# Four-layer graph neural network with GAT and multi-head attention layers

A Trainium2 kernel in raw Bass, and a series of changes to it. Each change is traced through the code, then its result is given.

The kernel runs four graph layers over a batch, taking two batch items per step as two streams with separate SBUF buffers and four PSUM banks each. Sync loads `x_in[s]` and stores `x_out[s]`, the tensor engine does matmuls and transposes, scalar does exponentials and copies out of PSUM, vector does statistics, masking and normalisation, and gpsimd computes `rstd[s]` and residual sums. A setup part loads weights, builds masks and folds `W1` with `W2` before the step loops of vector and the tensor engine begin. Setup uses plain semaphores; inside the step loops, the ordering between engines, and the waits for a fresh result on the same engine, go through a `Signal`: one semaphore per stream, awaited at `i * per_step + n`. A signal is right only if each step raises it by exactly `per_step`.

## The inputs

The reference program's inputs, by name, type and shape:

~~~text
x: float32 [32, 512, 256]
adj: int32 [512, 512]
L0_gnn_W1: float32 [256, 256]
L0_gnn_W2: float32 [256, 256]
L0_gnn_W3: float32 [256, 256]
L1_gnn_W: float32 [256, 256]
L1_gnn_a: float32 [128]
L2_gnn_Wq: float32 [256, 256]
L2_gnn_bq: float32 [256]
L2_gnn_Wk: float32 [256, 256]
L2_gnn_bk: float32 [256]
L2_gnn_Wv: float32 [256, 256]
L2_gnn_bv: float32 [256]
L2_gnn_Wo: float32 [256, 256]
L2_gnn_bo: float32 [256]
L2_gnn_gamma: float32 [256]
L2_gnn_beta: float32 [256]
L3_gnn_W: float32 [4, 256, 64]
L3_gnn_a: float32 [4, 128]
~~~

## The kernel

This version passes the check below.

~~~python
import concourse.bass as bass
from concourse import mybir
from contextlib import ExitStack
def gnn_stack_kernel(nc, x, adj, W1, W2, W3, gat1_W, gat1_a, Wq, bq, Wk, bk, Wv, bv, Wo, bo,
                     gamma, beta, gat3_W, gat3_a, out):
    f32 = mybir.dt.float32
    i32 = mybir.dt.int32
    ALU = mybir.AluOpType
    ACT = mybir.ActivationFunctionType
    AX = mybir.AxisListType
    P = 128
    B, N, C = x.shape
    NT = N // P
    KT = C // P
    H = gat3_W.shape[0]
    D = C // H
    QE = C + 2 * H
    DV = D + 1
    ST = 2
    STEPS = B // ST
    EPS = 1e-5
    SLOPE = 0.2
    MASKED = -1e30
    LOWEST = -3e38
    QK_SCALE = float(D) ** -0.5
    GAT = {1: 0, 3: 1}
    NORMS = {0: 0, 1: 1, 2: 2, "inner": 3, 3: 4}
    streams = range(ST)
    ctx = ExitStack()
    with ctx:
        def sb(name, shape, dt=f32):
            return ctx.enter_context(nc.sbuf_tensor(name, shape, dt))
        ident = sb("ident", [P, P])
        minus_half = sb("minus_half", [P, NT])
        adjT = sb("adjT", [P, NT, N])
        mask_pos = sb("mask_pos", [P, NT, N])
        mask_nz = sb("mask_nz", [P, NT, N])
        wA = sb("wA", [P, KT, C])
        w3 = sb("w3", [P, KT, C])
        wgat = sb("wgat", [P, 2, KT, QE])
        a_bc = sb("a_bc", [P, 2, H, 2 * D])
        wqkvo = sb("wqkvo", [P, 4, KT, C])
        b_qk = sb("b_qk", [P, 2, KT])
        b_rows = sb("b_rows", [P, 4, C])
        def per_stream(name, shape):
            return [sb(f"{name}{s}", shape) for s in streams]
        x_in = per_stream("x_in", [P, NT, C])
        xc = per_stream("xc", [P, NT, C])
        x_out = per_stream("x_out", [P, NT, C])
        stats = per_stream("stats", [P, NT, 6])
        mv = per_stream("mv", [P, NT, 2])
        rstd = per_stream("rstd", [P, NT])
        hn = per_stream("hn", [P, NT, C])
        hT = per_stream("hT", [P, KT, N])
        qT = per_stream("qT", [P, KT, N])
        kT = per_stream("kT", [P, KT, N])
        vals = per_stream("vals", [P, NT, H * DV])
        qx = per_stream("qx", [P, NT, QE])
        prob = per_stream("prob", [P, 2, NT, N])
        probT = per_stream("probT", [P, 2, NT, N])
        rowmax = per_stream("rowmax", [P, H, NT])
        negmax = per_stream("negmax", [P, H, NT])
        rowsum = per_stream("rowsum", [P, H, NT])
        rinv = per_stream("rinv", [P, H, NT])
        dmax = per_stream("dmax", [H, 1])
        gexp = per_stream("gexp", [P, 3, NT, H])
        gval = per_stream("gval", [P, 3, NT, H])
        adj_i = probT[0][:, 0, :, :].bitcast(i32)
        adj_pos = probT[0][:, 1, :, :]
        w12 = probT[1][:, 0, 0:2, :].rearrange("p a (k c) -> p a k c", k=KT)
        w12T = probT[1][:, 0, 2:4, :].rearrange("p a (k c) -> p a k c", k=KT)
        wa_tmp = probT[1][:, 1, 0:2, :].rearrange("p a (k h d) -> p a k h d", k=KT, h=H)
        row_any = sb("row_any", [P, NT])
        part_any = sb("part_any", [P, 1])
        all_any = sb("all_any", [1, 1])
        minus_one = sb("minus_one", [P, 1])
        ps = [ctx.enter_context(nc.psum_tensor(f"ps{s}", [P, 4, 512], f32)) for s in streams]
        def sem(name):
            return ctx.enter_context(nc.semaphore(name))
        consts_in = sem("consts_in")
        bias_in = sem("bias_in")
        ident_ok = sem("ident_ok")
        masks_ok = sem("masks_ok")
        setup_pe = sem("setup_pe")
        setup_ok = sem("setup_ok")
        wa_ok = sem("wa_ok")
        poison_ok = sem("poison_ok")
        dve_waits = sem("dve_waits")
        pe_waits = sem("pe_waits")
        pool_waits = sem("pool_waits")
        class Signal:
            def __init__(self, name, per_step):
                self.name, self.per_step = name, per_step
                self.sems = [sem(f"{name}{s}") for s in streams]
            def wait(self, eng, s, i, n):
                eng.wait_ge(self.sems[s], i * self.per_step + n)
            def wait_apart(self, eng, s, i, n, waits_done):
                self.wait(eng, s, i, n)
                eng.sem_inc(waits_done, 1)
            def __getitem__(self, s):
                return self.sems[s]
        x_loaded = Signal("x_loaded", 16)
        x_stored = Signal("x_stored", 16)
        out_free = Signal("out_free", 1)
        out_ready = Signal("out_ready", 1)
        x_ready = Signal("x_ready", 2)
        x1_ready = Signal("x1_ready", 1)
        stats_ok = Signal("stats_ok", 5)
        mv_ready = Signal("mv_ready", 5)
        var_eps = Signal("var_eps", 5)
        rstd_ready = Signal("rstd_ready", 5)
        hn_ready = Signal("hn_ready", 4)
        hTp_ready = Signal("hTp_ready", 4)
        hT_ready = Signal("hT_ready", 4)
        uTp_ready = Signal("uTp_ready", 1)
        uT_ready = Signal("uT_ready", 1)
        valp_ready = Signal("valp_ready", 2)
        val_ready = Signal("val_ready", 2)
        e_ready = Signal("e_ready", NT + H * NT)
        masked = Signal("masked", NT + H * NT)
        shift_a = Signal("shift_a", 1)
        shift_ready = Signal("shift_ready", 1 + H)
        lrelu_ready = Signal("lrelu_ready", NT)
        p_ready = Signal("p_ready", NT + H * NT)
        pTp_ready = Signal("pTp_ready", NT + H * NT)
        pT_act = Signal("pT_act", (NT + H * NT) // 2)
        pT_dve = Signal("pT_dve", (NT + H * NT) // 2)
        agg0_ready = Signal("agg0_ready", 1)
        rinv0 = Signal("rinv0", 1)
        agg0_norm = Signal("agg0_norm", 1)
        q_ready = Signal("q_ready", 2)
        qx_ready = Signal("qx_ready", 2)
        dT_ready = Signal("dT_ready", 2)
        dmax_ready = Signal("dmax_ready", 2)
        dmax_bc = Signal("dmax_bc", 2)
        delta_a = Signal("delta_a", 2)
        gexp_ready = Signal("gexp_ready", 2)
        gval_ready = Signal("gval_ready", 2)
        gvals_ready = Signal("gvals_ready", 2)
        r_ready = Signal("r_ready", 2 * H)
        gP_ready = Signal("gP_ready", 2 * H)
        gagg_ready = Signal("gagg_ready", 2 * H)
        grinv = Signal("grinv", 2 * H)
        gnorm = Signal("gnorm", 2 * H)
        zmin_ready = Signal("zmin_ready", 2)
        elu_e = Signal("elu_e", 2)
        elu_r = Signal("elu_r", 2)
        xr_ready = Signal("xr_ready", 2)
        qkp_ready = Signal("qkp_ready", 1)
        qT_ready = Signal("qT_ready", 1)
        kT_ready = Signal("kT_ready", 1)
        agg2_ready = Signal("agg2_ready", H)
        rinv2 = Signal("rinv2", H)
        agg2_norm = Signal("agg2_norm", H)
        oTp_ready = Signal("oTp_ready", 1)
        oT_ready = Signal("oT_ready", 1)
        wop_ready = Signal("wop_ready", 1)
        o_ready = Signal("o_ready", 1)
        on_ready = Signal("on_ready", 1)
        ln_mul = Signal("ln_mul", 1)
        ln_add = Signal("ln_add", 1)
        x_dram = x.rearrange("(i s) (t p) c -> i s p t c", s=ST, p=P)
        out_dram = out.rearrange("(i s) (t p) c -> i s p t c", s=ST, p=P)
        def rows(ap):
            return ap.rearrange("(t p) n -> p t n", p=P)
        CONST_DMAS = [
            (adj_i[:, :, :], rows(adj)),
            (w12[:, 0, :, :], rows(W1)), (w12[:, 1, :, :], rows(W2)), (w3[:, :, :], rows(W3)),
            (wgat[:, 0, :, 0:C], rows(gat1_W)),
            *[(wgat[:, 1, k, 0:C].rearrange("p (h d) -> p h d", h=H),
               gat3_W[:, k * P:(k + 1) * P, :].rearrange("h p d -> p h d")) for k in range(KT)],
            *[(wqkvo[:, n, :, :], rows(w)) for n, w in enumerate((Wq, Wk, Wv, Wo))],
        ]
        BIAS_DMAS = [
            *[(b_qk[:, n, :], b.rearrange("(t p) -> p t", p=P)) for n, b in enumerate((bq, bk))],
            *[(b_rows[:, n, :], b.rearrange("(o c) -> o c", o=1).broadcast_to([P, C]))
              for n, b in enumerate((bv, bo, gamma, beta))],
            *[(a_bc[:, 0, h, :], gat1_a.rearrange("(o c) -> o c", o=1).broadcast_to([P, 2 * D]))
              for h in range(H)],
            *[(a_bc[:, 1, h, :], gat3_a[h:h + 1, :].broadcast_to([P, 2 * D])) for h in range(H)],
        ]
        CONSTS = 16 * len(CONST_DMAS)
        BIASES = 16 * len(BIAS_DMAS)
        def two_banks(s, first):
            return ps[s][:, first:first + 2, :].rearrange("p b (t c) -> p (b t) c", c=C)
        def att(layer, h, t):
            return t if layer == 0 else NT + h * NT + t
        block = ctx.enter_context(nc.Block())
        @block.sync
        def _(sp):
            for dst, src in CONST_DMAS:
                sp.dma_start(dst, src).then_inc(consts_in, 16)
            for s in streams:
                sp.sem_inc(out_free[s], 1)
                sp.dma_start(x_in[s][:, :, :], x_dram[0, s]).then_inc(x_loaded[s], 16)
            with sp.Fori(1, STEPS) as i:
                before = sp.snap(i - 1)
                taken = sp.snap((i - 1) * x_ready.per_step + 1)
                stored = sp.snap(i * 16)
                for s in streams:
                    sp.wait_ge(x_ready[s], taken)
                    sp.dma_start(x_in[s][:, :, :], x_dram[i, s]).then_inc(x_loaded[s], 16)
                for s in streams:
                    sp.wait_ge(out_ready[s], i)
                    sp.dma_start(out_dram[before, s], x_out[s][:, :, :]).then_inc(x_stored[s], 16)
                for s in streams:
                    sp.wait_ge(x_stored[s], stored)
                    sp.sem_inc(out_free[s], 1)
            for s in streams:
                sp.wait_ge(out_ready[s], STEPS)
                sp.dma_start(out_dram[STEPS - 1, s], x_out[s][:, :, :]).then_inc(x_stored[s], 16)
            for s in streams:
                sp.wait_ge(x_stored[s], 16 * STEPS)
        @block.gpsimd
        def _(pool):
            nc.gpsimd.memset(ident[:, :], 0.0).then_inc(ident_ok, 1)
            nc.gpsimd.memset(minus_half[:, :], -0.5).then_inc(ident_ok, 1)
            for dst, src in BIAS_DMAS:
                pool.dma_start(dst, src, allow_slow_non_contiguous=True).then_inc(bias_in, 16)
            pool.wait_ge(ident_ok, 2)
            nc.gpsimd.affine_select(out=ident[:, :], in_=ident[:, :], compare_op=ALU.not_equal,
                                    fill=1.0, base=0, pattern=[[-1, P]],
                                    channel_multiplier=1).then_inc(ident_ok, 1)
            def deviation(i, s, norm):
                n = NORMS[norm]
                mv_ready.wait_apart(pool, s, i, n + 1, pool_waits)
                nc.gpsimd.tensor_scalar(rstd[s][:, :], mv[s][:, :, 1], EPS, None,
                                        ALU.add).then_inc(var_eps[s], 1)
                var_eps.wait(pool, s, i, n + 1)
                nc.gpsimd.tensor_tensor(rstd[s][:, :], rstd[s][:, :], minus_half[:, :],
                                        ALU.pow).then_inc(rstd_ready[s], 1)
            def gat_values(i, s, layer):
                g = GAT[layer]
                gval_ready.wait(pool, s, i, g + 1)
                out = vals[s][:, :, :].rearrange("p t (h e) -> p t h e", h=H)
                for t in range(NT):
                    v = gval[s][:, 0, t, :].unsqueeze(2).broadcast_to([P, H, D])
                    nc.gpsimd.tensor_tensor(
                        out[:, t, :, 0:D], qx[s][:, t, 0:C].rearrange("p (h d) -> p h d", h=H), v,
                        ALU.mult)
                nc.gpsimd.tensor_copy(out[:, :, :, D], gval[s][:, 0, :, :]).then_inc(gvals_ready[s], 1)
            def gat_residual(i, s, layer):
                g = GAT[layer]
                elu_r.wait(pool, s, i, g + 1)
                nc.gpsimd.tensor_tensor(prob[s][:, 0, :, 0:C], prob[s][:, 0, :, 0:C], xc[s][:, :, :],
                                        ALU.add).then_inc(xr_ready[s], 1)
            pool.wait_ge(ident_ok, 3)
            with pool.Fori(0, STEPS) as i:
                for s in streams:
                    deviation(i, s, 0)
                for s in streams:
                    agg0_norm.wait(pool, s, i, 1)
                    nc.gpsimd.tensor_tensor(xc[s][:, :, :], x_in[s][:, :, :], hn[s][:, :, :],
                                            ALU.add).then_inc(x_ready[s], 1)
                for layer in (1, 3):
                    for s in streams:
                        deviation(i, s, layer)
                    for s in streams:
                        gat_values(i, s, layer)
                    for s in streams:
                        gat_residual(i, s, layer)
                    if layer == 3:
                        break
                    for s in streams:
                        deviation(i, s, 2)
                    for s in streams:
                        deviation(i, s, "inner")
                    for s in streams:
                        on_ready.wait(pool, s, i, 1)
                        nc.gpsimd.tensor_tensor(
                            hn[s][:, :, :], hn[s][:, :, :],
                            b_rows[:, 2, :].unsqueeze(1).broadcast_to([P, NT, C]),
                            ALU.mult).then_inc(ln_mul[s], 1)
                        ln_mul.wait(pool, s, i, 1)
                        nc.gpsimd.tensor_tensor(
                            hn[s][:, :, :], hn[s][:, :, :],
                            b_rows[:, 3, :].unsqueeze(1).broadcast_to([P, NT, C]),
                            ALU.add).then_inc(ln_add[s], 1)
                        ln_add.wait(pool, s, i, 1)
                        nc.gpsimd.tensor_tensor(xc[s][:, :, :], xc[s][:, :, :], hn[s][:, :, :],
                                                ALU.add).then_inc(x_ready[s], 1)
        @block.scalar
        def _(act):
            def h_transposed(i, s, layer):
                hTp_ready.wait(act, s, i, layer + 1)
                nc.scalar.activation(hT[s][:, :, :], ps[s][:, 0:2, :], ACT.Relu).then_inc(hT_ready[s], 1)
            def exponentials(i, s, layer, h, t):
                a = att(layer, h, t)
                buf = h % 2
                scale = 1.0 if layer == 0 else QK_SCALE
                if layer == 0:
                    lrelu_ready.wait(act, s, i, t + 1)
                if t == 0:
                    shift_ready.wait(act, s, i, 1 if layer == 0 else h + 2)
                nc.scalar.activation(prob[s][:, buf, t, :], prob[s][:, buf, t, :], ACT.Exp,
                                     bias=negmax[s][:, h, t:t + 1], scale=scale,
                                     accum_out=rowsum[s][:, h, t:t + 1]).then_inc(p_ready[s], 1)
            def weights_out(i, s, layer, h, t):
                a = att(layer, h, t)
                bank = (2 + t) % 4 if layer == 0 else 2
                pTp_ready.wait(act, s, i, a + 1)
                nc.scalar.copy(probT[s][:, 0, :, t * P:(t + 1) * P],
                               ps[s][:, bank, :].rearrange("p (j n) -> p j n", j=NT)).then_inc(pT_act[s], 1)
            def gat(i, layer):
                g = GAT[layer]
                for s in streams:
                    q_ready.wait(act, s, i, g + 1)
                    nc.scalar.copy(qx[s][:, :, :], ps[s][:, :, 0:QE]).then_inc(qx_ready[s], 1)
                for s in streams:
                    gexp_ready.wait(act, s, i, g + 1)
                    for n, scale in enumerate((SLOPE, 1 - SLOPE, 1.0)):
                        last = nc.scalar.activation(gval[s][:, n, :, :], gexp[s][:, n, :, :], ACT.Exp,
                                                    scale=scale)
                    last.then_inc(gval_ready[s], 1)
                for s in streams:
                    gnorm.wait(act, s, i, g * H + H)
                    nc.scalar.activation(prob[s][:, 0, :, 0:C], hn[s][:, :, :],
                                         ACT.Relu).then_inc(elu_r[s], 1)
                    zmin_ready.wait(act, s, i, g + 1)
                    nc.scalar.activation(prob[s][:, 1, :, 0:C], prob[s][:, 1, :, 0:C],
                                         ACT.Exp).then_inc(elu_e[s], 1)
            act.wait_ge(bias_in, BIASES)
            with act.Fori(0, STEPS) as i:
                for s in streams:
                    h_transposed(i, s, 0)
                for s in streams:
                    uTp_ready.wait(act, s, i, 1)
                    nc.scalar.copy(qT[s][:, :, :], ps[s][:, 2:4, :]).then_inc(uT_ready[s], 1)
                for t in range(NT):
                    for s in streams:
                        exponentials(i, s, 0, 0, t)
                for t in range(0, NT, 2):
                    for s in streams:
                        weights_out(i, s, 0, 0, t)
                for s in streams:
                    h_transposed(i, s, 1)
                gat(i, 1)
                for s in streams:
                    h_transposed(i, s, 2)
                for s in streams:
                    qkp_ready.wait(act, s, i, 1)
                    for k in range(KT):
                        last = nc.scalar.activation(qT[s][:, k, :], ps[s][:, k, :], ACT.Identity,
                                                    bias=b_qk[:, 0, k:k + 1])
                    last.then_inc(qT_ready[s], 1)
                for h in range(-1, H):
                    if h >= 0:
                        for t in range(0, NT, 2):
                            for s in streams:
                                weights_out(i, s, 2, h, t)
                    if h + 1 < H:
                        for t in range(NT):
                            for s in streams:
                                exponentials(i, s, 2, h + 1, t)
                for s in streams:
                    oTp_ready.wait(act, s, i, 1)
                    nc.scalar.copy(qT[s][:, :, :], ps[s][:, 0:2, :]).then_inc(oT_ready[s], 1)
                for s in streams:
                    h_transposed(i, s, 3)
                gat(i, 3)
        @block.vector
        def _(dve):
            dve.wait_ge(consts_in, CONSTS)
            nc.vector.tensor_scalar(adj_pos[:, :, :], adj_i[:, :, :], 0, None, ALU.is_gt).then_inc(masks_ok, 1)
            nc.vector.tensor_scalar(mask_pos[:, :, :], adj_i[:, :, :], 0, MASKED, ALU.is_le, ALU.mult)
            nc.vector.tensor_scalar(mask_nz[:, :, :], adj_i[:, :, :], 0, MASKED, ALU.is_equal,
                                    ALU.mult).then_inc(masks_ok, 1)
            dve.wait_ge(bias_in, BIASES)
            n = 0
            for g in range(2):
                for side in range(2):
                    for k in range(KT):
                        if g:
                            dve.wait_ge(wa_ok, n - 4 + 1)
                        nc.vector.tensor_tensor(
                            wa_tmp[:, side, k, :, :],
                            wgat[:, g, k, 0:C].rearrange("p (h d) -> p h d", h=H),
                            a_bc[:, g, :, side * D:(side + 1) * D], ALU.mult).then_inc(wa_ok, 1)
                        n += 1
                        dve.wait_ge(wa_ok, n)
                        nc.vector.reduce_sum(wgat[:, g, k, C + side * H:C + (side + 1) * H],
                                             wa_tmp[:, side, k, :, :], AX.X).then_inc(wa_ok, 1)
                        n += 1
            dve.wait_ge(masks_ok, 2)
            nc.vector.reduce_max(row_any[:, :], mask_nz[:, :, :], AX.X).then_inc(poison_ok, 1)
            dve.wait_ge(poison_ok, 1)
            nc.vector.tensor_reduce(part_any[:, :], row_any[:, :], AX.X, ALU.min).then_inc(poison_ok, 1)
            dve.wait_ge(setup_pe, 1)
            nc.vector.tensor_copy(w12T[:, :, :, :].rearrange("p a k c -> p (a k) c"),
                                  ps[1][:, :, 0:C]).then_inc(setup_ok, 1)
            dve.wait_ge(setup_pe, 2)
            nc.vector.tensor_copy(adjT[:, :, :], ps[0][:, :, :]).then_inc(setup_ok, 1)
            dve.wait_ge(setup_pe, 3)
            nc.vector.tensor_copy(wA[:, :, :], ps[1][:, 0:KT, 0:C]).then_inc(setup_ok, 1)
            dve.wait_ge(setup_pe, 4)
            nc.vector.tensor_reduce(all_any[:, :], ps[0][0:1, 0, 0:P], AX.X, ALU.min).then_inc(setup_ok, 1)
            dve.wait_ge(setup_pe, 5)
            nc.vector.tensor_scalar(minus_one[:, :], ps[0][:, 1, 0:1], 1e30, 0.0, ALU.mult,
                                    ALU.mult).then_inc(poison_ok, 1)
            dve.wait_ge(poison_ok, 3)
            nc.vector.tensor_scalar(minus_one[:, :], minus_one[:, :], -1.0, None,
                                    ALU.add).then_inc(setup_ok, 1)
            dve.wait_ge(setup_ok, 5)
            def statistics(i, s, norm, rows_of):
                n = NORMS[norm]
                for t in range(NT):
                    last = nc.vector.bn_stats(stats[s][:, t, :], rows_of[:, t, :])
                last.then_inc(stats_ok[s], 1)
                stats_ok.wait_apart(dve, s, i, n + 1, dve_waits)
                for t in range(NT):
                    last = nc.vector.bn_aggr(mv[s][:, t, :], stats[s][:, t, :])
                last.then_inc(mv_ready[s], 1)
            def normalised(i, s, norm, rows_of, ready):
                rstd_ready.wait(dve, s, i, NORMS[norm] + 1)
                for t in range(NT):
                    last = nc.vector.tensor_scalar(hn[s][:, t, :], rows_of[:, t, :], mv[s][:, t, 0:1],
                                                   rstd[s][:, t:t + 1], ALU.subtract, ALU.mult)
                last.then_inc(ready[s], 1)
            def norm_layer(i, layer):
                for s in streams:
                    if layer == 0:
                        x_loaded.wait(dve, s, i, 16)
                    else:
                        x_wait(i, s, layer)
                    statistics(i, s, layer, x_in[s] if layer == 0 else xc[s])
                for s in streams:
                    normalised(i, s, layer, x_in[s] if layer == 0 else xc[s], hn_ready)
            def x_wait(i, s, layer):
                x_ready_by = {1: (x_ready, 1), 2: (x1_ready, 1), 3: (x_ready, 2)}
                signal, n = x_ready_by[layer]
                signal.wait(dve, s, i, n)
            def masked_max(i, s, layer, h, t):
                a = att(layer, h, t)
                buf = h % 2
                bank = (2 + t) % 4 if layer == 0 else t % 2
                mask = mask_pos if layer == 0 else mask_nz
                e_ready.wait_apart(dve, s, i, a + 1, dve_waits)
                nc.vector.tensor_tensor_reduce(
                    out=prob[s][:, buf, t, :], in0=ps[s][:, bank, :], in1=mask[:, t, :], scale=1.0,
                    scalar=LOWEST, op0=ALU.add, op1=ALU.max,
                    accum_out=rowmax[s][:, h, t:t + 1]).then_inc(masked[s], 1)
            def weights_out(i, s, layer, h, t):
                a = att(layer, h, t)
                bank = (2 + t) % 4 if layer == 0 else 2
                pTp_ready.wait(dve, s, i, a + 1)
                nc.vector.tensor_copy(probT[s][:, 0, :, t * P:(t + 1) * P],
                                      ps[s][:, bank, :].rearrange("p (j n) -> p j n", j=NT)).then_inc(pT_dve[s], 1)
            def gat(i, layer):
                g = GAT[layer]
                for s in streams:
                    dT_ready.wait(dve, s, i, g + 1)
                    nc.vector.reduce_max(dmax[s][:, :], ps[s][0:H, 0, :], AX.X).then_inc(dmax_ready[s], 1)
                for s in streams:
                    dmax_bc.wait(dve, s, i, g + 1)
                    top = ps[s][:, 1, 0:H].unsqueeze(1).broadcast_to([P, NT, H])
                    nc.vector.tensor_tensor(gexp[s][:, 0, :, :], qx[s][:, :, C + H:QE], top, ALU.subtract)
                    nc.vector.tensor_tensor(gexp[s][:, 1, :, :], qx[s][:, :, C + H:QE], top, ALU.subtract)
                    nc.vector.tensor_tensor(gexp[s][:, 2, :, :], qx[s][:, :, C:C + H], top,
                                            ALU.add).then_inc(delta_a[s], 1)
                for s in streams:
                    delta_a.wait(dve, s, i, g + 1)
                    nc.vector.tensor_scalar(gexp[s][:, 2, :, :], gexp[s][:, 2, :, :], -(1 - SLOPE), 0.0,
                                            ALU.mult, ALU.min).then_inc(gexp_ready[s], 1)
                for h in range(H + 1):
                    if h < H:
                        for s in streams:
                            r_ready.wait(dve, s, i, g * H + h + 1)
                            for t in range(NT):
                                last = nc.vector.scalar_tensor_tensor(
                                    out=probT[s][:, h % 2, t, :], in0=ps[s][:, 2 + h % 2, :],
                                    scalar=gval[s][:, 1, t, h:h + 1], in1=adjT[:, t, :],
                                    op0=ALU.max, op1=ALU.mult)
                            last.then_inc(gP_ready[s], 1)
                    if h:
                        for s in streams:
                            gat_norm(i, s, g, h - 1)
                for s in streams:
                    gnorm.wait(dve, s, i, g * H + H)
                    nc.vector.tensor_scalar(prob[s][:, 1, :, 0:C], hn[s][:, :, :], 0.0, None,
                                            ALU.min).then_inc(zmin_ready[s], 1)
                for s in streams:
                    xr_ready.wait(dve, s, i, g + 1)
                    elu_e.wait(dve, s, i, g + 1)
                    if layer == 3:
                        out_free.wait(dve, s, i, 1)
                    dst, ready = (xc, x1_ready) if layer == 1 else (x_out, out_ready)
                    nc.vector.scalar_tensor_tensor(
                        out=dst[s][:, :, :], in0=prob[s][:, 1, :, 0:C], scalar=minus_one[:, 0:1],
                        in1=prob[s][:, 0, :, 0:C], op0=ALU.add, op1=ALU.add).then_inc(ready[s], 1)
            def gat_norm(i, s, g, h):
                n = g * H + h + 1
                agg = ps[s][:, h % 2, 0:NT * DV].rearrange("p (t e) -> p t e", t=NT)
                gagg_ready.wait(dve, s, i, n)
                nc.vector.reciprocal(rinv[s][:, h, :], agg[:, :, D]).then_inc(grinv[s], 1)
                grinv.wait(dve, s, i, n)
                nc.vector.tensor_tensor(
                    hn[s][:, :, h * D:(h + 1) * D], agg[:, :, 0:D],
                    rinv[s][:, h, :].unsqueeze(2).broadcast_to([P, NT, D]), ALU.mult).then_inc(gnorm[s], 1)
            with dve.Fori(0, STEPS) as i:
                norm_layer(i, 0)
                for s in streams:
                    valp_ready.wait(dve, s, i, 1)
                    nc.vector.tensor_copy(vals[s][:, :, 0:C], two_banks(s, 0)).then_inc(val_ready[s], 1)
                for t in range(NT):
                    for s in streams:
                        masked_max(i, s, 0, 0, t)
                    for s in streams:
                        masked.wait(dve, s, i, t + 1)
                        nc.vector.scalar_tensor_tensor(
                            out=prob[s][:, 0, t, :], in0=prob[s][:, 0, t, :], scalar=SLOPE,
                            in1=prob[s][:, 0, t, :], op0=ALU.mult, op1=ALU.max).then_inc(lrelu_ready[s], 1)
                for s in streams:
                    nc.vector.scalar_tensor_tensor(
                        out=negmax[s][:, 0, :], in0=rowmax[s][:, 0, :], scalar=SLOPE,
                        in1=rowmax[s][:, 0, :], op0=ALU.mult, op1=ALU.max).then_inc(shift_a[s], 1)
                for s in streams:
                    shift_a.wait(dve, s, i, 1)
                    nc.vector.tensor_scalar(negmax[s][:, 0, :], negmax[s][:, 0, :], -1.0, None,
                                            ALU.mult).then_inc(shift_ready[s], 1)
                for t in range(1, NT, 2):
                    for s in streams:
                        weights_out(i, s, 0, 0, t)
                for s in streams:
                    agg0_ready.wait(dve, s, i, 1)
                    nc.vector.reciprocal(rinv[s][:, 0, :], rowsum[s][:, 0, :]).then_inc(rinv0[s], 1)
                for s in streams:
                    rinv0.wait(dve, s, i, 1)
                    for t in range(NT):
                        last = nc.vector.tensor_scalar(hn[s][:, t, :], two_banks(s, 2)[:, t, :],
                                                       rinv[s][:, 0, t:t + 1], 0.0, ALU.mult, ALU.max)
                    last.then_inc(agg0_norm[s], 1)
                norm_layer(i, 1)
                gat(i, 1)
                norm_layer(i, 2)
                for s in streams:
                    qkp_ready.wait(dve, s, i, 1)
                    for k in range(KT):
                        last = nc.vector.tensor_scalar(kT[s][:, k, :], ps[s][:, 2 + k, :],
                                                       b_qk[:, 1, k:k + 1], None, ALU.add)
                    last.then_inc(kT_ready[s], 1)
                for s in streams:
                    valp_ready.wait(dve, s, i, 2)
                    nc.vector.tensor_tensor(vals[s][:, :, 0:C], two_banks(s, 0),
                                            b_rows[:, 0, :].unsqueeze(1).broadcast_to([P, NT, C]),
                                            ALU.add).then_inc(val_ready[s], 1)
                for h in range(-1, H):
                    if h + 1 < H:
                        for t in range(NT):
                            for s in streams:
                                masked_max(i, s, 2, h + 1, t)
                        for s in streams:
                            masked.wait(dve, s, i, att(2, h + 2, 0))
                            nc.vector.tensor_scalar(negmax[s][:, h + 1, :], rowmax[s][:, h + 1, :],
                                                    -QK_SCALE, None, ALU.mult).then_inc(shift_ready[s], 1)
                    if h >= 0:
                        for t in range(1, NT, 2):
                            for s in streams:
                                weights_out(i, s, 2, h, t)
                        for s in streams:
                            agg2_ready.wait(dve, s, i, h + 1)
                            nc.vector.reciprocal(rinv[s][:, h, :], rowsum[s][:, h, :]).then_inc(rinv2[s], 1)
                        for s in streams:
                            rinv2.wait(dve, s, i, h + 1)
                            nc.vector.tensor_tensor(
                                hn[s][:, :, h * D:(h + 1) * D],
                                ps[s][:, 3, 0:NT * D].rearrange("p (t d) -> p t d", t=NT),
                                rinv[s][:, h, :].unsqueeze(2).broadcast_to([P, NT, D]),
                                ALU.mult).then_inc(agg2_norm[s], 1)
                for s in streams:
                    wop_ready.wait(dve, s, i, 1)
                    nc.vector.tensor_tensor(hn[s][:, :, :], two_banks(s, 2),
                                            b_rows[:, 1, :].unsqueeze(1).broadcast_to([P, NT, C]),
                                            ALU.add).then_inc(o_ready[s], 1)
                for s in streams:
                    o_ready.wait(dve, s, i, 1)
                    statistics(i, s, "inner", hn[s])
                for s in streams:
                    normalised(i, s, "inner", hn[s], on_ready)
                norm_layer(i, 3)
                gat(i, 3)
        @block.tensor
        def _(pe):
            pe.wait_ge(ident_ok, 3)
            pe.wait_ge(consts_in, CONSTS)
            for w in range(2):
                for k in range(KT):
                    for c in range(KT):
                        last = nc.tensor.transpose(ps[1][:, w * KT + k, c * P:(c + 1) * P],
                                                   w12[:, w, c, k * P:(k + 1) * P], ident[:, :])
            last.then_inc(setup_pe, 1)
            pe.wait_ge(masks_ok, 1)
            for j in range(NT):
                for t in range(NT):
                    last = nc.tensor.transpose(ps[0][:, j, t * P:(t + 1) * P],
                                               adj_pos[:, t, j * P:(j + 1) * P], ident[:, :])
            last.then_inc(setup_pe, 1)
            pe.wait_ge(setup_ok, 1)
            for c in range(KT):
                for k in range(KT):
                    last = nc.tensor.matmul(ps[1][:, c, 0:C], w12T[:, 0, k, c * P:(c + 1) * P],
                                            w12T[:, 1, k, :], start=(k == 0), stop=(k == KT - 1))
            last.then_inc(setup_pe, 1)
            pe.wait_ge(setup_ok, 2)
            pe.wait_ge(poison_ok, 2)
            nc.tensor.transpose(ps[0][0:1, 0, 0:P], part_any[:, 0:1], ident[:, :]).then_inc(setup_pe, 1)
            pe.wait_ge(setup_ok, 4)
            nc.tensor.transpose(ps[0][:, 1, 0:1], all_any[0:1, 0:1].broadcast_to([1, P]),
                                ident[0:1, 0:1]).then_inc(setup_pe, 1)
            pe.wait_ge(setup_ok, 5)
            def transposed(i, layer):
                for s in streams:
                    hn_ready.wait(pe, s, i, layer + 1)
                    for t in range(NT):
                        for k in range(KT):
                            last = nc.tensor.transpose(ps[s][:, k, t * P:(t + 1) * P],
                                                       hn[s][:, t, k * P:(k + 1) * P], ident[:, :])
                    last.then_inc(hTp_ready[s], 1)
            def to_rows(s, src, w, bank, width):
                for t in range(NT):
                    for k in range(KT):
                        last = nc.tensor.matmul(two_banks(s, bank)[:, t, :], src[s][:, k, t * P:(t + 1) * P],
                                                w[:, k, 0:width], start=(k == 0), stop=(k == KT - 1))
                return last
            def to_columns(s, w, bank):
                for m in range(KT):
                    for k in range(KT):
                        last = nc.tensor.matmul(ps[s][:, bank + m, :], w[:, k, m * P:(m + 1) * P],
                                                hT[s][:, k, :], start=(k == 0), stop=(k == KT - 1))
                return last
            def weights_transposed(i, s, layer, h, t):
                a = att(layer, h, t)
                bank = (2 + t) % 4 if layer == 0 else 2
                p_ready.wait(pe, s, i, a + 1)
                if layer == 2 and (h or t):
                    (pT_dve if t % 2 == 0 else pT_act).wait(pe, s, i, (a - 1) // 2 + 1)
                for j in range(NT):
                    last = nc.tensor.transpose(ps[s][:, bank, j * P:(j + 1) * P],
                                               prob[s][:, h % 2, t, j * P:(j + 1) * P], ident[:, :])
                last.then_inc(pTp_ready[s], 1)
            def gat(i, layer):
                g = GAT[layer]
                transposed(i, layer)
                for s in streams:
                    hT_ready.wait(pe, s, i, layer + 1)
                    for t in range(NT):
                        for k in range(KT):
                            last = nc.tensor.matmul(ps[s][:, t, 0:QE], hT[s][:, k, t * P:(t + 1) * P],
                                                    wgat[:, g, k, :], start=(k == 0), stop=(k == KT - 1))
                    last.then_inc(q_ready[s], 1)
                for s in streams:
                    qx_ready.wait(pe, s, i, g + 1)
                    for t in range(NT):
                        last = nc.tensor.transpose(ps[s][0:H, 0, t * P:(t + 1) * P], qx[s][:, t, C + H:QE],
                                                   ident[:, :])
                    last.then_inc(dT_ready[s], 1)
                for s in streams:
                    dmax_ready.wait_apart(pe, s, i, g + 1, pe_waits)
                    nc.tensor.transpose(ps[s][:, 1, 0:H], dmax[s][:, 0:1].broadcast_to([H, P]),
                                        ident[0:H, 0:H]).then_inc(dmax_bc[s], 1)
                for h in range(-1, H):
                    if h + 1 < H:
                        for s in streams:
                            if h < 0:
                                gval_ready.wait(pe, s, i, g + 1)
                            for t in range(NT):
                                last = nc.tensor.transpose(
                                    ps[s][:, 2 + (h + 1) % 2, t * P:(t + 1) * P],
                                    gval[s][:, 2, t, h + 1:h + 2].broadcast_to([P, P]), ident[:, :])
                            last.then_inc(r_ready[s], 1)
                    if h >= 0:
                        for s in streams:
                            if h == 0:
                                gvals_ready.wait(pe, s, i, g + 1)
                            gP_ready.wait(pe, s, i, g * H + h + 1)
                            for t in range(NT):
                                for j in range(NT):
                                    last = nc.tensor.matmul(
                                        ps[s][:, h % 2, t * DV:(t + 1) * DV],
                                        probT[s][:, h % 2, j, t * P:(t + 1) * P],
                                        vals[s][:, j, h * DV:(h + 1) * DV],
                                        start=(j == 0), stop=(j == NT - 1))
                            last.then_inc(gagg_ready[s], 1)
            with pe.Fori(0, STEPS) as i:
                transposed(i, 0)
                for s in streams:
                    hT_ready.wait(pe, s, i, 1)
                    to_columns(s, wA, 2).then_inc(uTp_ready[s], 1)
                for s in streams:
                    to_rows(s, hT, w3, 0, C).then_inc(valp_ready[s], 1)
                for t in range(NT):
                    for s in streams:
                        if t == 0:
                            uT_ready.wait(pe, s, i, 1)
                        if t == 2:
                            val_ready.wait(pe, s, i, 1)
                        for k in range(KT):
                            last = nc.tensor.matmul(ps[s][:, (2 + t) % 4, :], qT[s][:, k, t * P:(t + 1) * P],
                                                    hT[s][:, k, :], start=(k == 0), stop=(k == KT - 1))
                        last.then_inc(e_ready[s], 1)
                for t in range(NT + 1):
                    for s in streams:
                        if t < NT:
                            weights_transposed(i, s, 0, 0, t)
                    for s in streams:
                        if t:
                            u = t - 1
                            (pT_act if u % 2 == 0 else pT_dve).wait(pe, s, i, u // 2 + 1)
                            for j in range(NT):
                                last = nc.tensor.matmul(two_banks(s, 2)[:, u, :],
                                                        probT[s][:, 0, j, u * P:(u + 1) * P],
                                                        vals[s][:, j, 0:C], start=(j == 0), stop=(j == NT - 1))
                            if u == NT - 1:
                                last.then_inc(agg0_ready[s], 1)
                gat(i, 1)
                transposed(i, 2)
                for s in streams:
                    hT_ready.wait(pe, s, i, 3)
                    to_columns(s, wqkvo[:, 0, :, :], 0)
                    to_columns(s, wqkvo[:, 1, :, :], 2).then_inc(qkp_ready[s], 1)
                for s in streams:
                    qT_ready.wait(pe, s, i, 1)
                    to_rows(s, hT, wqkvo[:, 2, :, :], 0, C).then_inc(valp_ready[s], 1)
                for h in range(-1, H):
                    if h + 1 < H:
                        g = h + 1
                        at = slice((g % 2) * D, (g % 2 + 1) * D)
                        for t in range(NT):
                            for s in streams:
                                if g == 0 and t == 0:
                                    kT_ready.wait(pe, s, i, 1)
                                    val_ready.wait(pe, s, i, 2)
                                elif g or t >= 2:
                                    masked.wait(pe, s, i, att(2, g, t) - 1)
                                nc.tensor.matmul(ps[s][:, t % 2, :], qT[s][at, g // 2, t * P:(t + 1) * P],
                                                 kT[s][at, g // 2, :], start=True,
                                                 stop=True).then_inc(e_ready[s], 1)
                    if h >= 0:
                        for t in range(NT + 1):
                            for s in streams:
                                if t < NT:
                                    weights_transposed(i, s, 2, h, t)
                            for s in streams:
                                if t:
                                    u = t - 1
                                    a = att(2, h, u)
                                    (pT_act if u % 2 == 0 else pT_dve).wait(pe, s, i, a // 2 + 1)
                                    if u == 0 and h:
                                        agg2_norm.wait(pe, s, i, h)
                                    for j in range(NT):
                                        last = nc.tensor.matmul(
                                            ps[s][:, 3, u * D:(u + 1) * D],
                                            probT[s][:, 0, j, u * P:(u + 1) * P],
                                            vals[s][:, j, h * D:(h + 1) * D],
                                            start=(j == 0), stop=(j == NT - 1))
                                    if u == NT - 1:
                                        last.then_inc(agg2_ready[s], 1)
                for s in streams:
                    agg2_norm.wait(pe, s, i, H)
                    for t in range(NT):
                        for k in range(KT):
                            last = nc.tensor.transpose(ps[s][:, k, t * P:(t + 1) * P],
                                                       hn[s][:, t, k * P:(k + 1) * P], ident[:, :])
                    last.then_inc(oTp_ready[s], 1)
                for s in streams:
                    oT_ready.wait(pe, s, i, 1)
                    to_rows(s, qT, wqkvo[:, 3, :, :], 2, C).then_inc(wop_ready[s], 1)
                gat(i, 3)
_INS = ["x", "adj", "L0_gnn_W1", "L0_gnn_W2", "L0_gnn_W3", "L1_gnn_W", "L1_gnn_a", "L2_gnn_Wq",
        "L2_gnn_bq", "L2_gnn_Wk", "L2_gnn_bk", "L2_gnn_Wv", "L2_gnn_bv", "L2_gnn_Wo", "L2_gnn_bo",
        "L2_gnn_gamma", "L2_gnn_beta", "L3_gnn_W", "L3_gnn_a"]
def kernel(**inputs):
    import numpy as np
    import concourse.bacc as bacc
    from concourse.bass_utils import run_bass_kernel_spmd
    nc = bacc.Bacc("TRN2", target_bir_lowering=False, num_devices=1)
    arrays, args = {}, []
    for name in _INS:
        a = np.ascontiguousarray(inputs[name])
        arrays[f"in_{name}"] = a
        args.append(nc.dram_tensor(f"in_{name}", a.shape, mybir.dt.from_np(a.dtype),
                                   kind="ExternalInput").ap())
    out = nc.dram_tensor("out_x", inputs["x"].shape, mybir.dt.float32, kind="ExternalOutput").ap()
    gnn_stack_kernel(nc, *args, out)
    r = run_bass_kernel_spmd(nc, [arrays], core_ids=[0])
    return r.results[0]["out_x"]
~~~

## The check

Each version is built for the chip and then run in the instruction-level simulator with its race detector on. The run must end, and the outputs must be finite and agree with the reference within bounds. A version can fail by a data race (a PSUM bank conflict among them), a semaphore race, a deadlock, NaN or inf, wrong values, a read of memory that it has not written, or a refusal by the build. The simulator fills memory that was never written with NaN and refuses most reads of bytes that still belong to an earlier tile.

## Change 1, to the kernel above

~~~diff
--- before.py
+++ after.py
@@ -103,8 +103,9 @@
         x_stored = Signal("x_stored", 16)
         out_free = Signal("out_free", 1)
         out_ready = Signal("out_ready", 1)
-        x_ready = Signal("x_ready", 2)
+        x_ready = Signal("x_ready", 1)
         x1_ready = Signal("x1_ready", 1)
+        x2_ready = Signal("x2_ready", 1)
         stats_ok = Signal("stats_ok", 5)
         mv_ready = Signal("mv_ready", 5)
         var_eps = Signal("var_eps", 5)
@@ -157,8 +158,7 @@
         wop_ready = Signal("wop_ready", 1)
         o_ready = Signal("o_ready", 1)
         on_ready = Signal("on_ready", 1)
-        ln_mul = Signal("ln_mul", 1)
-        ln_add = Signal("ln_add", 1)
+        xb_ready = Signal("xb_ready", 1)
         x_dram = x.rearrange("(i s) (t p) c -> i s p t c", s=ST, p=P)
         out_dram = out.rearrange("(i s) (t p) c -> i s p t c", s=ST, p=P)
         def rows(ap):
@@ -264,21 +264,13 @@
                     for s in streams:
                         deviation(i, s, 2)
                     for s in streams:
+                        hn_ready.wait(pool, s, i, 3)
+                        nc.gpsimd.tensor_tensor(
+                            xc[s][:, :, :], xc[s][:, :, :],
+                            b_rows[:, 3, :].unsqueeze(1).broadcast_to([P, NT, C]),
+                            ALU.add).then_inc(xb_ready[s], 1)
+                    for s in streams:
                         deviation(i, s, "inner")
-                    for s in streams:
-                        on_ready.wait(pool, s, i, 1)
-                        nc.gpsimd.tensor_tensor(
-                            hn[s][:, :, :], hn[s][:, :, :],
-                            b_rows[:, 2, :].unsqueeze(1).broadcast_to([P, NT, C]),
-                            ALU.mult).then_inc(ln_mul[s], 1)
-                        ln_mul.wait(pool, s, i, 1)
-                        nc.gpsimd.tensor_tensor(
-                            hn[s][:, :, :], hn[s][:, :, :],
-                            b_rows[:, 3, :].unsqueeze(1).broadcast_to([P, NT, C]),
-                            ALU.add).then_inc(ln_add[s], 1)
-                        ln_add.wait(pool, s, i, 1)
-                        nc.gpsimd.tensor_tensor(xc[s][:, :, :], xc[s][:, :, :], hn[s][:, :, :],
-                                                ALU.add).then_inc(x_ready[s], 1)
         @block.scalar
         def _(act):
             def h_transposed(i, s, layer):
@@ -416,17 +408,20 @@
                     last = nc.vector.tensor_scalar(hn[s][:, t, :], rows_of[:, t, :], mv[s][:, t, 0:1],
                                                    rstd[s][:, t:t + 1], ALU.subtract, ALU.mult)
                 last.then_inc(ready[s], 1)
+            def layer_statistics(i, s, layer):
+                if layer == 0:
+                    x_loaded.wait(dve, s, i, 16)
+                else:
+                    x_wait(i, s, layer)
+                statistics(i, s, layer, x_in[s] if layer == 0 else xc[s])
             def norm_layer(i, layer):
-                for s in streams:
-                    if layer == 0:
-                        x_loaded.wait(dve, s, i, 16)
-                    else:
-                        x_wait(i, s, layer)
-                    statistics(i, s, layer, x_in[s] if layer == 0 else xc[s])
+                if layer < 2:
+                    for s in streams:
+                        layer_statistics(i, s, layer)
                 for s in streams:
                     normalised(i, s, layer, x_in[s] if layer == 0 else xc[s], hn_ready)
             def x_wait(i, s, layer):
-                x_ready_by = {1: (x_ready, 1), 2: (x1_ready, 1), 3: (x_ready, 2)}
+                x_ready_by = {1: (x_ready, 1), 2: (x1_ready, 1), 3: (x2_ready, 1)}
                 signal, n = x_ready_by[layer]
                 signal.wait(dve, s, i, n)
             def masked_max(i, s, layer, h, t):
@@ -462,8 +457,8 @@
                     nc.vector.tensor_scalar(gexp[s][:, 2, :, :], gexp[s][:, 2, :, :], -(1 - SLOPE), 0.0,
                                             ALU.mult, ALU.min).then_inc(gexp_ready[s], 1)
                 for h in range(H + 1):
-                    if h < H:
-                        for s in streams:
+                    for s in streams:
+                        if h < H:
                             r_ready.wait(dve, s, i, g * H + h + 1)
                             for t in range(NT):
                                 last = nc.vector.scalar_tensor_tensor(
@@ -487,6 +482,8 @@
                     nc.vector.scalar_tensor_tensor(
                         out=dst[s][:, :, :], in0=prob[s][:, 1, :, 0:C], scalar=minus_one[:, 0:1],
                         in1=prob[s][:, 0, :, 0:C], op0=ALU.add, op1=ALU.add).then_inc(ready[s], 1)
+                    if layer == 1:
+                        layer_statistics(i, s, 2)
             def gat_norm(i, s, g, h):
                 n = g * H + h + 1
                 agg = ps[s][:, h % 2, 0:NT * DV].rearrange("p (t e) -> p t e", t=NT)
@@ -571,11 +568,25 @@
                     nc.vector.tensor_tensor(hn[s][:, :, :], two_banks(s, 2),
                                             b_rows[:, 1, :].unsqueeze(1).broadcast_to([P, NT, C]),
                                             ALU.add).then_inc(o_ready[s], 1)
-                for s in streams:
                     o_ready.wait(dve, s, i, 1)
                     statistics(i, s, "inner", hn[s])
                 for s in streams:
-                    normalised(i, s, "inner", hn[s], on_ready)
+                    mv_ready.wait(dve, s, i, NORMS["inner"] + 1)
+                    for t in range(NT):
+                        last = nc.vector.scalar_tensor_tensor(
+                            out=hn[s][:, t, :], in0=hn[s][:, t, :], scalar=mv[s][:, t, 0:1],
+                            in1=b_rows[:, 2, :], op0=ALU.subtract, op1=ALU.mult)
+                    last.then_inc(on_ready[s], 1)
+                for s in streams:
+                    on_ready.wait(dve, s, i, 1)
+                    xb_ready.wait(dve, s, i, 1)
+                    rstd_ready.wait(dve, s, i, NORMS["inner"] + 1)
+                    for t in range(NT):
+                        last = nc.vector.scalar_tensor_tensor(
+                            out=xc[s][:, t, :], in0=hn[s][:, t, :], scalar=rstd[s][:, t:t + 1],
+                            in1=xc[s][:, t, :], op0=ALU.mult, op1=ALU.add)
+                    last.then_inc(x2_ready[s], 1)
+                    layer_statistics(i, s, 3)
                 norm_layer(i, 3)
                 gat(i, 3)
         @block.tensor
~~~

The change moves the inner norm's scaling and residual sum from gpsimd to vector, adds beta into `xc[s]` earlier, and computes layer 2 and 3 statistics as each stream's `xc[s]` is finished. Two things are to be checked: whether gpsimd's write of `xc[s]` falls between `normalised`'s layer 2 read and vector's update, and whether `mv[s]` and `rstd[s]` keep the inner values until their last read.

`normalised` for layer 2 reads `xc[s]`, and its last `tensor_scalar` brings `hn_ready[s]` to 4i + 3. Vector's queue is strict FIFO, as the Trainium skill's PSUM page states, so all four row tiles are read by then. Gpsimd's beta sum follows `hn_ready.wait(pool, s, i, 3)` and raises `xb_ready[s]`; vector's write `out=xc[s][:, t, :]` follows `xb_ready.wait(dve, s, i, 1)`. The sum lies between the two. Gpsimd queues it before `deviation(i, s, "inner")`, so it waits for no inner value.

The inner `mv[s]` is complete at `mv_ready` 5i + 4. Vector reads the mean in its subtraction; gpsimd reads the variance before raising `rstd_ready` to 5i + 4, which vector awaits before using `rstd[s]`. `layer_statistics(i, s, 3)` rewrites `mv[s]` only after `x2_ready`, behind those reads, and gpsimd rewrites `rstd[s]` only after `mv_ready` 5i + 5.

`x_ready` now gets one increment a step, matching its declaration. The re-nested loop in `gat` emits the same instructions.

Verdict: it passes the check.

Result: the version passed the check.

## Change 2, on top of change 1

~~~diff
--- before.py
+++ after.py
@@ -119,9 +119,8 @@
         val_ready = Signal("val_ready", 2)
         e_ready = Signal("e_ready", NT + H * NT)
         masked = Signal("masked", NT + H * NT)
-        shift_a = Signal("shift_a", 1)
-        shift_ready = Signal("shift_ready", 1 + H)
-        lrelu_ready = Signal("lrelu_ready", NT)
+        shift_a = Signal("shift_a", NT)
+        shift_ready = Signal("shift_ready", NT + H)
         p_ready = Signal("p_ready", NT + H * NT)
         pTp_ready = Signal("pTp_ready", NT + H * NT)
         pT_act = Signal("pT_act", (NT + H * NT) // 2)
@@ -281,9 +280,9 @@
                 buf = h % 2
                 scale = 1.0 if layer == 0 else QK_SCALE
                 if layer == 0:
-                    lrelu_ready.wait(act, s, i, t + 1)
-                if t == 0:
-                    shift_ready.wait(act, s, i, 1 if layer == 0 else h + 2)
+                    shift_ready.wait(act, s, i, t + 1)
+                elif t == 0:
+                    shift_ready.wait(act, s, i, NT + h + 1)
                 nc.scalar.activation(prob[s][:, buf, t, :], prob[s][:, buf, t, :], ACT.Exp,
                                      bias=negmax[s][:, h, t:t + 1], scale=scale,
                                      accum_out=rowsum[s][:, h, t:t + 1]).then_inc(p_ready[s], 1)
@@ -466,8 +465,7 @@
                                     scalar=gval[s][:, 1, t, h:h + 1], in1=adjT[:, t, :],
                                     op0=ALU.max, op1=ALU.mult)
                             last.then_inc(gP_ready[s], 1)
-                    if h:
-                        for s in streams:
+                        if h:
                             gat_norm(i, s, g, h - 1)
                 for s in streams:
                     gnorm.wait(dve, s, i, g * H + H)
@@ -505,15 +503,15 @@
                         masked.wait(dve, s, i, t + 1)
                         nc.vector.scalar_tensor_tensor(
                             out=prob[s][:, 0, t, :], in0=prob[s][:, 0, t, :], scalar=SLOPE,
-                            in1=prob[s][:, 0, t, :], op0=ALU.mult, op1=ALU.max).then_inc(lrelu_ready[s], 1)
-                for s in streams:
-                    nc.vector.scalar_tensor_tensor(
-                        out=negmax[s][:, 0, :], in0=rowmax[s][:, 0, :], scalar=SLOPE,
-                        in1=rowmax[s][:, 0, :], op0=ALU.mult, op1=ALU.max).then_inc(shift_a[s], 1)
-                for s in streams:
-                    shift_a.wait(dve, s, i, 1)
-                    nc.vector.tensor_scalar(negmax[s][:, 0, :], negmax[s][:, 0, :], -1.0, None,
-                                            ALU.mult).then_inc(shift_ready[s], 1)
+                            in1=prob[s][:, 0, t, :], op0=ALU.mult, op1=ALU.max)
+                        nc.vector.scalar_tensor_tensor(
+                            out=negmax[s][:, 0, t:t + 1], in0=rowmax[s][:, 0, t:t + 1], scalar=SLOPE,
+                            in1=rowmax[s][:, 0, t:t + 1], op0=ALU.mult,
+                            op1=ALU.max).then_inc(shift_a[s], 1)
+                    for s in streams:
+                        shift_a.wait(dve, s, i, t + 1)
+                        nc.vector.tensor_scalar(negmax[s][:, 0, t:t + 1], negmax[s][:, 0, t:t + 1], -1.0,
+                                                None, ALU.mult).then_inc(shift_ready[s], 1)
                 for t in range(1, NT, 2):
                     for s in streams:
                         weights_out(i, s, 0, 0, t)
~~~

The change computes layer 0's `negmax[s]` one column per tile, replaces `lrelu_ready` with `shift_ready`, and interleaves `gat_norm` with the `probT[s]` writes stream by stream. Two things are to be checked: whether each `shift_ready` count awaited in `exponentials` covers both the `prob[s]` tile and its `negmax[s]` column, and whether the new `gat_norm` order agrees with the tensor engine's order of `r_ready` and `gagg_ready`.

For each `t`, vector queues per stream the leaky scaling of `prob[s][:, 0, t, :]`, then the write of `negmax[s][:, 0, t:t + 1]`, which raises `shift_a[s]`. The next stream loop awaits `t + 1` of it and negates the column, raising `shift_ready[s]`. Tile and column both precede increment t + 1 on one FIFO queue, and scalar awaits exactly that increment. Layer 0 raises 4 and each of layer 2's four heads raises 1, so head `h` is final at `NT + h + 1`. The totals, 8 and 4, equal `NT + H` and `NT`.

In pass `h`, vector writes `probT[s]` for head `h` and then runs `gat_norm` for head `h - 1`, one stream after the other. The tensor engine raises `r_ready` of head `h` for both streams before either aggregation of head `h - 1`, and that aggregation needs `gP_ready` from the previous pass and, for head 0, `gvals_ready`, which waits for nothing in these passes. No circle forms. Head `h + 2` reuses bank `h % 2` only after its own `gP_ready`, which vector raises behind `gat_norm` of head `h`. Pass 4 still reaches `gat_norm` for head 3.

Verdict: it passes the check.

Result: the version passed the check.

## Change 3, on top of change 2

~~~diff
--- before.py
+++ after.py
@@ -119,8 +119,9 @@
         val_ready = Signal("val_ready", 2)
         e_ready = Signal("e_ready", NT + H * NT)
         masked = Signal("masked", NT + H * NT)
-        shift_a = Signal("shift_a", NT)
-        shift_ready = Signal("shift_ready", NT + H)
+        shift_a = Signal("shift_a", 1)
+        shift_ready = Signal("shift_ready", 1 + H)
+        lrelu_ready = Signal("lrelu_ready", NT)
         p_ready = Signal("p_ready", NT + H * NT)
         pTp_ready = Signal("pTp_ready", NT + H * NT)
         pT_act = Signal("pT_act", (NT + H * NT) // 2)
~~~

The change declares `shift_a` with one count per step and `shift_ready` with `1 + H`, and declares `lrelu_ready` again, leaving the waits and increments as written. Two things are to be checked: whether the `shift_a` wait holds each negation of a `negmax[s]` column until that step's first write of it, and whether the `shift_ready` counts in `exponentials` are reached only after the same step's `negmax[s]` is final.

Each step raises `shift_a[s]` four times, once per tile, while the wait now asks for i + t + 1. Step 0 asks for 1 to 4, which fits. Step 1 starts at 4, and tiles 0 to 2 ask for 2 to 4, so that wait no longer holds those negations until the write of their column is done.

`shift_ready[s]` receives 4 + 4 = 8 increments a step, but its waits advance by 5. Step 0 asks for 1 to 8 in order. In step 1, `exponentials` asks for 6 at tile 0, and the count is already 8. Scalar therefore starts the in-place `ACT.Exp` on that `prob[s]` tile straight after its copies that raise `uT_ready`.

Vector's `masked_max` on the same tile waits only for `e_ready`, whose matmuls wait for the `uT_ready` copy and not for the exponential. The two writes of `prob[s]` are unordered, and the exponential takes values that step 1 has not produced. The `shift_a` fault is met later, because the negation stands behind `masked_max` in vector's queue.

Verdict: it fails with a data race.

Result: the version failed with a data race.

~~~text
RaceCondition: Single-core race (core 0)
WRITE(prob0) without proper synchronization with prior op WRITE(prob0) which is Activation instruction #105, but this WRITE is only synchronized with Activation instructions through #103.
Prior Instruction I-283 : ACT Activation wait:S[shift_ready0]>=R[Activation_tmp_280] out=[dt.float32@prob0_set:[[4096, 128], [1, 512]], dt.float32@rowsum0_set:[[16, 128], [1, 1]]] in=[dt.float32@prob0_set:[[4096, 128], [1, 512]], dt.float32@negmax0_set:[[16, 128], [1, 1]], 1, 0] func=ActivationFunctionType.Exp  update:S[p_ready0]++1
[cut]
~~~

## Change 4, on top of change 1

~~~diff
--- before.py
+++ after.py
@@ -408,16 +408,13 @@
                     last = nc.vector.tensor_scalar(hn[s][:, t, :], rows_of[:, t, :], mv[s][:, t, 0:1],
                                                    rstd[s][:, t:t + 1], ALU.subtract, ALU.mult)
                 last.then_inc(ready[s], 1)
-            def layer_statistics(i, s, layer):
-                if layer == 0:
-                    x_loaded.wait(dve, s, i, 16)
-                else:
-                    x_wait(i, s, layer)
-                statistics(i, s, layer, x_in[s] if layer == 0 else xc[s])
             def norm_layer(i, layer):
-                if layer < 2:
-                    for s in streams:
-                        layer_statistics(i, s, layer)
+                for s in streams:
+                    if layer == 0:
+                        x_loaded.wait(dve, s, i, 16)
+                    else:
+                        x_wait(i, s, layer)
+                    statistics(i, s, layer, x_in[s] if layer == 0 else xc[s])
                 for s in streams:
                     normalised(i, s, layer, x_in[s] if layer == 0 else xc[s], hn_ready)
             def x_wait(i, s, layer):
@@ -482,8 +479,6 @@
                     nc.vector.scalar_tensor_tensor(
                         out=dst[s][:, :, :], in0=prob[s][:, 1, :, 0:C], scalar=minus_one[:, 0:1],
                         in1=prob[s][:, 0, :, 0:C], op0=ALU.add, op1=ALU.add).then_inc(ready[s], 1)
-                    if layer == 1:
-                        layer_statistics(i, s, 2)
             def gat_norm(i, s, g, h):
                 n = g * H + h + 1
                 agg = ps[s][:, h % 2, 0:NT * DV].rearrange("p (t e) -> p t e", t=NT)
@@ -568,6 +563,7 @@
                     nc.vector.tensor_tensor(hn[s][:, :, :], two_banks(s, 2),
                                             b_rows[:, 1, :].unsqueeze(1).broadcast_to([P, NT, C]),
                                             ALU.add).then_inc(o_ready[s], 1)
+                for s in streams:
                     o_ready.wait(dve, s, i, 1)
                     statistics(i, s, "inner", hn[s])
                 for s in streams:
@@ -586,7 +582,6 @@
                             out=xc[s][:, t, :], in0=hn[s][:, t, :], scalar=rstd[s][:, t:t + 1],
                             in1=xc[s][:, t, :], op0=ALU.mult, op1=ALU.add)
                     last.then_inc(x2_ready[s], 1)
-                    layer_statistics(i, s, 3)
                 norm_layer(i, 3)
                 gat(i, 3)
         @block.tensor
~~~

The change removes `layer_statistics`, returns the statistics of layers 2 and 3 to `norm_layer`, and computes the inner statistics in a separate loop over the streams. Two things are to be checked: whether `statistics` reads `xc[s]` only after `x1_ready` or `x2_ready` reports that step's write, and whether vector's order of raising `mv_ready` lets gpsimd's `deviation` calls and `xb_ready` additions proceed without a circular wait.

`x1_ready[s]` is raised once a step, by the `scalar_tensor_tensor` that writes all of `xc[s]` at the end of layer 1's `gat`. `x2_ready[s]` is raised once a step, by the last of four row-tile sums into `xc[s]`; vector's FIFO queue puts the other three before it. In `norm_layer`, `x_wait(i, s, layer)` stands directly before `statistics` and asks for i + 1 of `x1_ready` for layer 2 and of `x2_ready` for layer 3. Each of these reads of `xc[s]` therefore follows that step's write.

Gpsimd's queue holds `deviation(i, s, 2)`, the beta sums, the inner deviations, then those of layer 3, each for both streams. Vector raises `mv_ready` to 5i + 3 for both streams before layer 2's `normalised` first awaits `rstd_ready`; `normalised` then raises the `hn_ready` that the beta sums await. Both inner statistics, 5i + 4, wait for `o_ready` and `stats_ok`, which vector itself raises, and precede the waits on `xb_ready` and the inner `rstd_ready`. Layer 3's statistics come after both streams' sums, so `mv[s]` is free and none of these waits closes a circle.

Verdict: it passes the check.

Result: the version passed the check.
